# A change to a kernel

A Trainium2 kernel in raw Bass. Each change is traced through the code before it is run; then its result is given, and at the end why.

## The inputs

The reference program's inputs, by name, type and shape:

~~~text
x: float32 [100000, 128]
src: int32 [25000]
dst: int32 [25000]
edge_attr_50: float32 [25000, 50]
edge_weight: float32 [25000]
L0_gnn_W_n2m: float32 [128, 64]
L0_gnn_W_edge: float32 [50, 64]
L0_gnn_W_q: float32 [64, 64]
L0_gnn_b_q: float32 [64]
L0_gnn_W_k: float32 [64, 64]
L0_gnn_b_k: float32 [64]
L0_gnn_W_v: float32 [64, 64]
L0_gnn_b_v: float32 [64]
L0_gnn_W_e: float32 [64, 64]
L0_gnn_W_skip: float32 [64, 64]
L0_gnn_b_skip: float32 [64]
L0_gnn_W_beta: float32 [192, 1]
L0_gnn_W_m2n: float32 [64, 128]
L1_gnn_w1: float32 [128, 128]
L1_gnn_w2: float32 [128, 128]
L1_gnn_b: float32 [128]
~~~

## The kernel

This version passes the check below. Parts that the changes do not touch are left out, as marked.

~~~python
from contextlib import ExitStack
import concourse.bass as bass
from concourse import mybir
F32 = mybir.dt.float32
BF16 = mybir.dt.bfloat16
I32 = mybir.dt.int32
ALU = mybir.AluOpType
ACT = mybir.ActivationFunctionType
AX_X = mybir.AxisListType.X
P = 128
D = 128
DM = 64
R = 50
H = 4
C = DM // H
NJ = 4
GN = NJ * P
U = 4
EPS = 1e-5
TOP = 88.0
FAR = 1e38
NZ = 3
NP = 1
QSCALE = 1.0 / C ** 0.5
def wait(eng, sem, value):
    if not (isinstance(value, int) and value <= 0):
        eng.wait_ge(sem, value)
def live(k, lag, n):
    return not isinstance(k, int) or 0 <= k - lag < n
def back(k, u, it, lag):
    return k - lag, (u - lag) % U, it + (u - lag) // U
def uses(n, slot):
    return -(-(n - slot) // U)
def run_steps(eng, n, lag, step):
    first, whole = max(1, -(-lag // U)), (n - 1) // U
    for k in range(first * U):
        step(k, k % U, k // U)
    with eng.Fori(first, whole) as it:
        for u in range(U):
            step(it * U + u, u, it)
    for k in range(whole * U, n + lag):
        step(k, k % U, k // U)
def all_steps(n, lag, step):
    for k in range(n + lag):
        step(k, k % U, k // U)
def gnn_kernel(nc, x, xT, src, dst, ea, eaT, ew, w_n2mT, w_edgeT, w_q, b_q, w_k, b_k, w_v, b_v,
               w_e, w_skip, b_skip, w_beta, w_m2n, w_1, w_2, b_1, out):
    N = x.shape[0]
    E = src.shape[1]
    T = -(-E // (P * U)) * U
    EP = P * T
    G = -(-N // (GN * U)) * U
    assert G == T and G * GN - N < GN and EP - E < T
    VLAST = T - (EP - E)
# ... lines 55 to 57 left out
    GC = G1 + 8
    UV = 12
    h_tab = nc.dram_tensor("h_tab", (N, D), F32, kind="Internal").ap()
    h_two = nc.dram_tensor("h_two", (GC * GN, D), F32, kind="Internal").ap()
    hd_scr = nc.dram_tensor("hd_scr", (T2, P, 2 * D), F32, kind="Internal").ap()
    dst_tab = nc.dram_tensor("dst_s", (EP + 2, 1), I32, kind="Internal").ap()
    ea_s = nc.dram_tensor("ea_s", (EP, R), F32, kind="Internal").ap()
    ea_t = ea_s.rearrange("(p t) r -> p t r", p=P)
    eaT_s = nc.dram_tensor("eaT_s", (T2, R, 2 * P), F32, kind="Internal").ap()
    src_tab = nc.dram_tensor("src_s", (E, 1), I32, kind="Internal").ap()
    ew_tab = nc.dram_tensor("ew_s", (E, 1), F32, kind="Internal").ap()
    dst_s, src_s, ew_s = (tab.rearrange("n a -> a n") for tab in (dst_tab, src_tab, ew_tab))
    with ExitStack() as ctx:
        def sb(name, shape, dt=F32):
            return ctx.enter_context(nc.sbuf_tensor(name, shape, dt))
        def sem(name):
            return ctx.enter_context(nc.semaphore(name))
        pt = ctx.enter_context(nc.psum_tensor("pt", [P, 2, 512], F32))
        pk = ctx.enter_context(nc.psum_tensor("pk", [P, 2, 512], F32))
        pd = ctx.enter_context(nc.psum_tensor("pd", [P, 2, NJ, 256], F32))
        pd_bank = pd[:, :, :, :].rearrange("p s (b j) n -> p s b (j n)", b=2)
        big = sb("big", [P, D * (T + 1)])
        xT_two = big[:, :].rearrange("p (t n) -> p t n", t=T + 1)
# ... lines 81 to 85 left out
        def scan_part(first, n):
            return scan_buf[:, H * first:H * (first + n)].rearrange("p (h t) -> p h t", h=H)
# ... lines 88 to 109 left out
        oT_own = sb("oT_own", [P, P])
        oT = [ring_b[:, 0, :], ring_b[:, 1, :], oT_own[:, :]]
        hd2 = [ring_a[:, 0:2, :].rearrange("p a f -> p (a f)"), ring_a[:, 2:4, :].rearrange("p a f -> p (a f)"),
               ring_b[:, 2:4, :].rearrange("p a f -> p (a f)"), hd_own[:, :]]
# ... lines 114 to 123 left out
        idx2 = sb("idx2", [P, U, 2], I32)
        em = sb("em", [P, 2, NJ])
        ep = sb("ep", [P, 2, NJ])
        beta = sb("beta", [P, 2, NJ])
        stats = sb("stats", [P, U, NJ // 2, 2, 3])
        lv = sb("lv", [P, U, NJ // 2, 2])
        rs = sb("rs", [P, U, NJ // 2, 2])
        nb = sb("nb", [P, U, NJ // 2, 2])
        def rs_of(ju, i):
            return rs[:, ju, i // 2, i % 2:i % 2 + 1]
        def nb_of(ju, i):
            return nb[:, ju, i // 2, i % 2:i % 2 + 1]
        def mean_of(ju, i):
            return stats[:, ju, i // 2, i % 2, 1:2]
        ident = sb("ident", [P, P])
        a_kv = sb("a_kv", [P, 2 * DM])
        a_q = sb("a_q", [P, DM])
        b_kvq = sb("b_kvq", [P, 3 * DM])
        w_sx = sb("w_sx", [P, 2 * D + 1])
        r_o = sb("r_o", [P, 2, 2 * D + 1])
        r_c = sb("r_c", [DM, D + 1])
        ones3 = sb("ones3", [P, P], BF16)
        bias3 = sb("bias3", [P, 3 * D + 1], BF16)
        w1_sb = sb("w1_sb", [P, D])
        w2_sb = sb("w2_sb", [P, D])
        bias_x2 = bias3[:, 0:D + 1].rearrange("p (a n) -> p a n", a=1).to_broadcast([P, 2, D + 1])
        bias_z4 = bias3[:, 2 * D + 1:3 * D + 1].rearrange("p (a n) -> p a n", a=1).to_broadcast([P, NJ, D])
        n2mT = hpre[0:DM, 0, 0:D]
        kvq_w = hpre[0:DM, 0, D:D + 3 * DM]
        e_w = hpre[0:DM, 0, 320:384]
        skip_w = hpre[0:DM, 0, 384:448]
        edgeT = hpre[0:DM, 0, 448:448 + R]
        m2n_w = hpre[0:DM, 1, 0:D]
        beta_w = hpre[0:DM, 1, 128:131]
        bskip = hpre[0:DM, 1, 132:133]
        wnsT = hpre[0:DM, 1, 136:264]
        brow = hout_own[0:1, 0, 0:3 * D + 1]
        brow_r = hout_own[0:1, 1, 0:3 * D + 1]
        brow_b = val[0:1, 0, :, :].rearrange("p c t -> p (c t)")[:, 0:1200].bitcast(BF16)\
# ... lines 163 to 171 left out
        CH = EP // 8
# ... lines 173 to 188 left out
        S = {n: sem(n) for n in (
            "w_in", "fill_e", "pad_in", "ea_cp", "z_cp", "edge_in", "edge_in2", "padded", "id0", "id1", "fills", "gp_fill", "wprod", "wcopy",
            "rows", "r_o", "rows_in", "dsteps", "issued", "drops", "drop_in", "checked", "ordered",
            "g_all", "g_iota", "g_rank", "ranked", "g_one", "g_ea", "g_out", "g_back", "g_turn",
            "t_a", "xsT_a", "kv_a", "q_a", "v_a", "pr_a", "al_a",
            "mm_d1", "cl_d1", "em_d1", "ep_d1", "be_d1", "pre_d1", "bn_d1", "lv_d1", "rs_d1", "nb_d1", "na_d1",
            "sc", "sc_pe", "sc_act",
            "os_b1", "t_b1", "oT_b1", "mm_b1", "cl_b1", "em_b1", "xb_b1", "ep_b1", "be_b1", "pre_b1", "bn_b1",
            "lv_b1", "rs_b1", "h_b1", "na_b1",
            "h_cp", "agg_b2", "run_b2", "t_d2", "hT_d2", "mm_d2", "u_d2", "bn_d2", "lv_d2", "rs_d2", "out_d2", "na_d2",
# ... lines 199 to 204 left out
        UG = U + 2
        GL = U
        hs_in = [sem(f"hs_in{i}") for i in range(UG)]
        n0 = N - GN
        def node0(g):
            return n0 if isinstance(g, int) and g == G - 1 else g * GN
        def rows_of(tab, g):
            b = node0(g)
            if isinstance(b, int):
                return tab[b:b + GN, :].rearrange("(p j) f -> p (j f)", j=NJ)
            return tab[bass.ds(b, GN), :].rearrange("(p j) f -> p (j f)", j=NJ)
        def store_group(eng, tab, st, j, ju):
            if isinstance(j, int) and j == G - 1:
                for q in range(U):
                    eng.wait_ge(ring[st][q], last - (16 if q == ju else 0))
            eng.dma_start(rows_of(tab, j), hout[ju]).then_inc(ring[st][ju], 16)
        val_row = val[:, :, :, :].rearrange("p h c t -> p (h c t)")
        hv_in = [sem(f"hv_in{i}") for i in range(UV)]
        def h_rows(g):
            if g < G1:
                return xg[:, g % U, :]
            i = (g - G1) % UV
            return val_row[:, i * GN:(i + 1) * GN]
        def h_sem(g):
            return ring["hg_in"][g % U] if g < G1 else hv_in[(g - G1) % UV]
        def h_uses(g):
            return 16 * (g // U + 1) if g < G1 else 16 * ((g - G1) // UV + 1)
        def bank_of(g):
            return (g - G1 + 1) % 2 if g >= G1 else 0
        block = ctx.enter_context(nc.Block())
        @block.sync
        def _(sp):
# ... lines 237 to 254 left out
            for i in range(3):
                sp.dma_start(bias3[i:i + 1, :], brow_b[0:1, i, :]).then_inc(S["rows_in"], 16)
            sp.wait_ge(S["r_o"], 1)
            sp.dma_start(r_o[DM:P, 1, :], r_o[0:DM, 0, :]).then_inc(S["rows_in"], 16)
            sp.wait_ge(S["ea_cp"], 16)
            sp.wait_ge(S["ordered"], 1)
# ... lines 261 to 276 left out
            def load_h(g):
                if U <= g < G1:
                    sp.wait_ge(S["u_d2"], g - U + 1)
                elif g >= G1 + UV:
                    sp.wait_ge(S["u_d2"], g - UV + 1)
                if g == G1:
                    sp.wait_ge(S["os_b1"], T2)
                if g == GC:
                    for q in range(U):
                        sp.wait_ge(ring["h_sc"][q], 32 * uses(T2, q))
                sp.dma_start(h_rows(g), rows_of(h_two if g < GC else h_tab, g)).then_inc(h_sem(g), 16)
# ... lines 288 to 317 left out
        def _(gp):
            gp.memset(ident[:, :], 0.0).then_inc(S["id0"], 1)
            gp.wait_ge(S["id0"], 1)
            gp.affine_select(out=ident[:, :], in_=ident[:, :], compare_op=ALU.not_equal, fill=1.0, base=0,
                             pattern=[[-1, P]], channel_multiplier=1).then_inc(S["id1"], 1)
            gp.wait_ge(S["checked"], 1)
            unsorted = gp.value_load(drop_i, min_val=0, max_val=1)
            with gp.If(unsorted > 0):
# ... lines 326 to 369 left out
                with gp.Fori(0, T2) as q:
                    for i in range(2):
# ... lines 372 to 374 left out
                        gp.dma_start(eaT_s[bass.ds(q, 1), :, i * P:(i + 1) * P].rearrange("a r p -> p (a r)"),
                                     ea_in[:, 0, :], allow_slow_non_contiguous=True).then_inc(S["g_turn"], 16)
                        gp.wait_ge(S["g_turn"], q * 64 + (32 * i + 32))
                gp.wait_ge(S["g_back"], 7 * 16)
# ... lines 379 to 394 left out
            for k in range(T2):
# ... lines 396 to 398 left out
                for i in range(2):
                    gp.indirect_dma_start(out=h_tab[:, :],
                                          out_offset=bass.IndirectOffsetOnAxis(ap=sidx[:, 2 * k + i:2 * k + i + 1], axis=0),
                                          in_=hd2[u][:, i * D:(i + 1) * D], in_offset=None, bounds_check=top_row,
                                          oob_is_err=False).then_inc(ring["h_sc"][u], 16)
            for q in range(U):
                gp.wait_ge(ring["h_sc"][q], 32 * uses(T2, q))
# ... lines 406 to 409 left out
            for k in range(T + GL):
# ... lines 411 to 417 left out
                if j >= 0:
                    gp.wait_ge(hs_in[j % UG], 16 * (j // UG + 1))
                    gp.tensor_tensor(agg[:, j, :], agg[:, j, :], ew_t[:, j:j + 1].to_broadcast([P, D]),
                                     ALU.mult).then_inc(S["agg_b2"], 1)
            for q in range(U):
                gp.wait_ge(ring["z_st"][q], last)
            for k in range(T):
# ... lines 425 to 427 left out
                gp.indirect_dma_start(out=out[:, :],
                                      out_offset=bass.IndirectOffsetOnAxis(ap=sidx[:, k:k + 1], axis=0),
                                      in_=hout[q % U][:, i * D:(i + 1) * D], in_offset=None, bounds_check=top_row,
                                      oob_is_err=False).then_inc(ring["z_sc"][q % U], 16)
        @block.tensor
        def _(pe):
            pe.wait_ge(S["w_in"], 16 * 16)
            pe.matmul(pk[:, 0, 0:3 * DM], n2mT, kvq_w, start=True, stop=True).then_inc(S["wprod"], 1)
            pe.matmul(pk[0:R, 1, 0:DM], edgeT, e_w, start=True, stop=True).then_inc(S["wprod"], 1)
            pe.matmul(pt[0:DM, 0, 0:P], skip_w, n2mT, start=True, stop=True).then_inc(S["wprod"], 1)
            pe.wait_ge(S["wcopy"], 2)
            pe.matmul(pt[:, 1, 0:D + 1], wnsT, r_c[:, :], start=True, stop=True).then_inc(S["wprod"], 1)
            pe.matmul(pd[0:1, 0, 0, 0:D + 1], bskip, r_c[:, :], start=True, stop=True).then_inc(S["wprod"], 1)
            pe.wait_ge(S["wcopy"], 5)
            pe.wait_ge(S["rows_in"], 4 * 16)
            pe.wait_ge(S["id1"], 1)
            for k in range(T + 1):
                if k > 0:
# ... lines 446 to 451 left out
                    pe.matmul(pk[:, j % 2, 0:3 * DM], pair[:, j // 2 % 2, j % 2 * P:(j % 2 + 1) * P], b_kvq[:, :],
                              start=True, stop=False)
                    pe.matmul(pk[:, j % 2, 0:2 * DM], xT_two[:, j + 1, :], a_kv[:, :], start=False, stop=False)
                    pe.matmul(pk[:, j % 2, 2 * DM:3 * DM], xT_two[:, j, :], a_q[:, :], start=False, stop=True)\
                        .then_inc(S["kv_a"], 1)
                if k < T:
# ... lines 458 to 460 left out
                    if k > 1:
                        pe.wait_ge(S["xsT_a"], k - 1)
                    pe.transpose(pt[:, u % 2, 0:P], ring_b[:, u, :], ident[:, :])
                    pe.transpose(pt[:, u % 2, P:2 * P], ring_a[:, u, :], ident[:, :]).then_inc(S["t_a"], 1)
                    pe.wait_ge(ring["xgT_in"][u], 16 * (k // U + 1))
                    if k > 1:
                        pe.wait_ge(S["pre_d1"], k - 1)
                    for b in range(2):
                        pe.matmul(pd[:, u % 2, 2 * b:2 * b + 2, 0:D + 1], ones3[:, :], bias_x2,
                                  start=True, stop=False)
                        for j in (2 * b, 2 * b + 1):
                            mm = pe.matmul(pd[:, u % 2, j, 0:D + 1], xgT[:, u, j * P:(j + 1) * P], w_sx[:, 0:D + 1],
                                           start=False, stop=j % 2 == 1)
                    mm.then_inc(S["mm_d1"], 1)
            pe.wait_ge(S["sc"], 1)
            pe.transpose(pt[0:H, 0, 0:P], sum_a[:, 0:H], ident[:, :])
            pe.transpose(pt[0:H, 0, P:2 * P], sum_b[:, 0:H], ident[:, :]).then_inc(S["sc_pe"], 1)
            pe.wait_ge(S["sc"], 2)
            pe.transpose(pt[:, 1, 0:H], cumT[0:H, 0:P], ident[0:H, 0:H]).then_inc(S["sc_pe"], 1)
            pe.wait_ge(S["sc"], 4)
            pe.transpose(pt[0:DM + H, 0, 0:P], sum_a[:, 0:DM + H], ident[:, :])
            pe.transpose(pt[0:DM + H, 0, P:2 * P], sum_b[:, 0:DM + H], ident[:, :]).then_inc(S["sc_pe"], 1)
            pe.wait_ge(S["sc"], 5)
            pe.transpose(pt[:, 1, 0:DM + H], cumT[0:DM + H, 0:P], ident[0:DM + H, 0:DM + H]).then_inc(S["sc_pe"], 1)
            pe.wait_ge(S["sc"], 6)
            def b1_turn(k):
                pe.wait_ge(S["os_b1"], k + 1)
                if k > 0:
                    pe.wait_ge(S["oT_b1"], k)
                pe.transpose(pt[:, 1, 0:P], o3[:, k % 2, :], ident[:, :]).then_inc(S["t_b1"], 1)
            def b1_product(j):
                pe.wait_ge(S["oT_b1"], j + 1)
                if j > 1:
                    pe.wait_ge(S["pre_b1"], j - 1)
                for i in range(2):
                    o = pd_bank[:, j % 2, i, 0:2 * D + 1]
                    pe.matmul(o, ones3[:, :], bias3[:, 0:2 * D + 1], start=True, stop=False)
                    pe.matmul(o, xdT_all[:, 2 * j + i, :], w_sx[:, :], start=False, stop=False)
                    mm = pe.matmul(o, oT[j % 3], r_o[:, i, :], start=False, stop=True)
                mm.then_inc(S["mm_b1"], 1)
            def d2_turn(g):
                pe.wait_ge(h_sem(g), h_uses(g))
                if g == G1:
                    pe.wait_ge(S["oT_b1"], T2)
                elif 0 < g <= G1 + 1:
                    pe.wait_ge(S["hT_d2"], g if g < G1 else g - 1)
                elif g > 0:
                    pe.wait_ge(S["hT_d2"], g - 1)
                for i in range(NJ):
                    mm = pe.transpose(pt[:, bank_of(g), i * P:(i + 1) * P], h_rows(g)[:, i * D:(i + 1) * D], ident[:, :])
                mm.then_inc(S["t_d2"], 1)
            def d2_product(g):
                pe.wait_ge(S["hT_d2"], g + 1)
                if g > 1:
                    pe.wait_ge(S["u_d2"], g - 1)
                pe.matmul(pk[:, g % 2, :].rearrange("p (j f) -> p j f", j=NJ), ones3[:, :], bias_z4,
                          start=True, stop=False)
                for i in range(NJ):
                    mm = pe.matmul(pk[:, g % 2, i * D:(i + 1) * D], xgT[:, g % 2, i * P:(i + 1) * P],
                                   w1_sb[:, :], start=False, stop=i == NJ - 1)
                mm.then_inc(S["mm_d2"], 1)
            b1_turn(0)
            b1_turn(1)
# ... lines 524 to 536 left out
            pe.wait_ge(S["sc"], 7)
            pe.transpose(pt[:, 0, 0:P], sum_a, ident[:, :])
            pe.transpose(pt[:, 0, P:2 * P], sum_b, ident[:, :]).then_inc(S["sc_pe"], 1)
            pe.wait_ge(S["sc"], 8)
            pe.transpose(pt[:, 1, 0:D], cumT[:, 0:P], ident[:, :]).then_inc(S["sc_pe"], 1)
            for k in range(T4 + 1):
                if k < T4:
# ... lines 544 to 547 left out
                    for i in range(NJ):
                        pe.transpose(pd_bank[:, u, 0, i * P:(i + 1) * P], xg[:, k % U, i * D:(i + 1) * D], ident[:, :])
                    pe.wait_ge(S["ag_c"], k + 1)
                    for i in range(NJ):
                        mm = pe.transpose(pd_bank[:, u, 1, i * P:(i + 1) * P], agg[:, NJ * k + i, :], ident[:, :])
                    mm.then_inc(S["t_c"], 1)
                if k > 0:
                    j = k - 1
                    pe.wait_ge(S["tc_c"], j + 1)
                    if j > 1:
                        pe.wait_ge(S["u_c"], j - 1)
                    pe.matmul(pk[:, j % 2, :].rearrange("p (j f) -> p j f", j=NJ), ones3[:, :], bias_z4,
                              start=True, stop=False)
                    for i in range(NJ):
                        o = pk[:, j % 2, i * D:(i + 1) * D]
                        pe.matmul(o, xgT[:, j % 2, i * P:(i + 1) * P], w1_sb[:, :], start=False, stop=False)
                        mm = pe.matmul(o, xgT[:, 2 + j % 2, i * P:(i + 1) * P], w2_sb[:, :], start=False,
                                       stop=i == NJ - 1)
                    mm.then_inc(S["mm_c"], 1)
        def inv_std(act, spread, per, log_v, r, mv_sem, lv_sem, rs_sem, j):
            wait(act, mv_sem, j + 1)
            act.activation(log_v, spread, ACT.Ln, bias=eps_c[:, 0:1], scale=per).then_inc(lv_sem, 1)
            wait(act, lv_sem, j + 1)
            act.activation(r, log_v, ACT.Exp, scale=-0.5).then_inc(rs_sem, 1)
        def exp_minus(act, e, logit, cl_sem, em_sem, j):
            act.activation(e, logit, ACT.Relu, bias=top_c[:, 0:1]).then_inc(cl_sem, 1)
            wait(act, cl_sem, j + 1)
            act.activation(e, e, ACT.Exp, bias=top_c[:, 0:1], scale=-1.0).then_inc(em_sem, 1)
        eps_c = sb("eps_c", [P, 1])
        top_c = sb("top_c", [P, 1])
        @block.scalar
        def _(act):
            loads = [(n2mT, w_n2mT), (kvq_w[:, 0:DM], w_k), (kvq_w[:, DM:2 * DM], w_v),
                     (kvq_w[:, 2 * DM:3 * DM], w_q), (e_w, w_e), (skip_w, w_skip), (edgeT, w_edgeT),
                     (m2n_w, w_m2n), (beta_w, w_beta), (bskip, b_skip),
                     (b_kvq[R:R + 1, 0:DM], b_k), (b_kvq[R:R + 1, DM:2 * DM], b_v),
                     (b_kvq[R:R + 1, 2 * DM:3 * DM], b_q), (brow[0:1, 2 * D + 1:3 * D + 1], b_1),
                     (w1_sb[:, :], w_1), (w2_sb[:, :], w_2)]
            act.wait_ge(S["fills"], 1)
            for to, of in loads:
                act.dma_start(to, of).then_inc(S["w_in"], 16)
            act.dma_start(ea_s[E:EP, :], zrows).then_inc(S["z_cp"], 16)
            act.dma_start(eaT_s[:, :, :].rearrange("q r n -> (q r) n"), eaT[:, :, :].rearrange("q r n -> (q r) n"))\
                .then_inc(S["ea_cp"], 16)
            act.preload_act_table_set("natural_log_exp_and_others")
            act.wait_ge(S["wprod"], 1)
            act.activation(a_kv[:, :], pk[:, 0, 0:2 * DM], ACT.Copy)
            act.activation(a_q[:, :], pk[:, 0, 2 * DM:3 * DM], ACT.Copy)
            act.wait_ge(S["wprod"], 2)
            act.activation(b_kvq[0:R, 0:DM], pk[0:R, 1, 0:DM], ACT.Copy)
            act.activation(b_kvq[0:R, DM:2 * DM], pk[0:R, 1, 0:DM], ACT.Copy)
            act.wait_ge(S["wprod"], 3)
            act.activation(wnsT, pt[0:DM, 0, 0:P], ACT.Copy).then_inc(S["wcopy"], 1)
            act.wait_ge(S["wprod"], 4)
            act.activation(w_sx[:, 0:D + 1], pt[:, 1, 0:D + 1], ACT.Copy).then_inc(S["wcopy"], 1)
            act.wait_ge(S["id1"], 1)
            act.activation(w_sx[:, D + 1:2 * D + 1], ident[:, :], ACT.Copy).then_inc(S["wcopy"], 1)
            def scale_rows(ju, n, first=0):
                for i in range(first, n):
                    ins = act.activation(hout[ju][:, i * D:(i + 1) * D], hpre[:, ju, i * D:(i + 1) * D],
                                         ACT.Identity, bias=nb_of(ju, i), scale=rs_of(ju, i))
                return ins
            act.wait_ge(S["z_cp"], 16)
            def step_a(k, u, it):
                if live(k, 1, T):
                    j, ju, _ = back(k, u, it, 1)
                    wait(act, S["kv_a"], j + 1)
                    wait(act, S["pr_a"], j - 1)
                    kv = pk[:, ju % 2, DM:2 * DM].rearrange("p (h c) -> p h c", h=H)
                    vo = val[:, :, :, j] if isinstance(j, int) else \
                        val[:, :, :, bass.ds(j, 1)].rearrange("p h c a -> p h (c a)")
                    act.activation(vo, kv, ACT.Copy).then_inc(S["v_a"], 1)
                    act.activation(q_sb[:, ju % 2, :], pk[:, ju % 2, 2 * DM:3 * DM], ACT.Copy).then_inc(S["q_a"], 1)
                if live(k, 0, T):
                    wait(act, S["t_a"], k + 1)
                    wait(act, S["kv_a"], k)
                    act.activation((xT_two[:, k:k + 2, :] if isinstance(k, int) else xT_two[:, bass.ds(k, 2), :])
                                   .rearrange("p a n -> p (a n)"), pt[:, u % 2, 0:2 * P], ACT.Copy)\
                        .then_inc(S["xsT_a"], 1)
                    wait(act, S["mm_d1"], k + 1)
                    wait(act, S["pre_d1"], k - 1)
                    exp_minus(act, em[:, u % 2, :], pd[:, u % 2, :, D], S["cl_d1"], S["em_d1"], k)
                if live(k, 3, T):
                    g, gu, itg = back(k, u, it, 3)
                    wait(act, S["nb_d1"], g + 1)
                    wait(act, ring["h_st"][gu], 16 * itg)
                    scale_rows(gu, NJ - 1)
                if live(k, 1, T):
                    wait(act, S["bn_d1"], j + 1)
                    act.activation(lv[:, ju, :, :], stats[:, ju, :, :, 2], ACT.Ln, bias=eps_c[:, 0:1], scale=1.0 / D)\
                        .then_inc(S["lv_d1"], 1)
                if live(k, 3, T):
                    scale_rows(gu, NJ, NJ - 1).then_inc(S["na_d1"], 1)
                if live(k, 1, T):
                    wait(act, S["lv_d1"], j + 1)
                    act.activation(rs[:, ju, :, :], lv[:, ju, :, :], ACT.Exp, scale=-0.5).then_inc(S["rs_d1"], 1)
                if live(k, 4, T):
                    g, gu, _ = back(k, u, it, 4)
                    wait(act, S["na_d1"], g + 1)
                    store_group(act, h_tab, "h_st", g, gu)
            all_steps(T, 4, step_a)
            act.wait_ge(S["sc"], 3)
            act.activation(decay[:, :, :], decay[:, :, :], ACT.Exp).then_inc(S["sc_act"], 1)
            act.activation(alpha[:, :, :], alpha[:, :, :], ACT.Exp).then_inc(S["sc_act"], 1)
            def b1_evict(k):
                act.wait_ge(S["t_b1"], k + 1)
                if k > 2:
                    act.wait_ge(S["mm_b1"], k - 2)
                act.activation(oT[k % 3], pt[:, 1, 0:P], ACT.Copy).then_inc(S["oT_b1"], 1)
            def b1_gate(j):
                act.wait_ge(S["mm_b1"], j + 1)
                if j > 1:
                    act.wait_ge(S["pre_b1"], j - 1)
                exp_minus(act, em[:, j % 2, 0:2], pd_bank[:, j % 2, :, D], S["cl_b1"], S["em_b1"], j)
                act.activation(pair[:, j % 2, :].rearrange("p (i f) -> p i f", i=2),
                               pd_bank[:, j % 2, :, D + 1:2 * D + 1], ACT.Copy).then_inc(S["xb_b1"], 1)
            def b1_rows(j):
                ju = j % U
                act.wait_ge(S["h_b1"], j + 1)
                if j >= U:
                    act.wait_ge(ring["h_sc"][ju], 32 * (j // U))
                    act.wait_ge(ring["hd_st"][ju], 16 * (j // U))
                for i in range(NP):
                    ins = act.activation(hd2[ju][:, i * D:(i + 1) * D], hpre_b[:, ju, i * D:(i + 1) * D],
                                         ACT.Identity, bias=nb_b[:, ju, i:i + 1], scale=rs_b[:, ju, i:i + 1])
                ins.then_inc(S["na_b1"], 1)
            def d2_evict(g):
                act.wait_ge(S["t_d2"], g + 1)
                if g > 1:
                    act.wait_ge(S["mm_d2"], g - 1)
                act.activation(xgT[:, g % 2, :], pt[:, bank_of(g), :], ACT.Copy).then_inc(S["hT_d2"], 1)
            def d2_rows(g):
                act.wait_ge(S["out_d2"], g + 1)
                if g >= U:
                    act.wait_ge(ring["z_st"][g % U], 16 * (g // U))
                scale_rows(g % U, NZ).then_inc(S["na_d2"], 1)
            def d2_store(g):
                act.wait_ge(S["na_d2"], g + 1)
                store_group(act, out, "z_st", g, g % U)
            def d2_spread(g):
                inv_std(act, stats[:, g % U, :, :, 2], 1.0 / D, lv[:, g % U, :, :], rs[:, g % U, :, :],
                        S["bn_d2"], S["lv_d2"], S["rs_d2"], g)
# ... lines 690 to 720 left out
            for k in range(T4 + 3):
# ... lines 722 to 725 left out
                if k < T4:
                    u = k % 2
                    act.wait_ge(S["t_c"], k + 1)
                    if k > 1:
                        act.wait_ge(S["mm_c"], k - 1)
                    act.activation(xgT[:, u, :], pd_bank[:, u, 0, :], ACT.Copy)
                    act.activation(xgT[:, 2 + u, :], pd_bank[:, u, 1, :], ACT.Copy).then_inc(S["tc_c"], 1)
        @block.vector
        def _(dve):
            chain = [0]
            s_ch = sem("chain")
            def link(ins):
                chain[0] += 1
                ins.then_inc(s_ch, 1)
                dve.wait_ge(s_ch, chain[0])
            dve.memset(pad_i[0:1, 0:P - 1], N)
            dve.memset(pad_i[0:1, P - 1:P], -1).then_inc(S["padded"], 1)
            dve.memset(brow, 0.0)
            dve.memset(zrows, 0.0)
            dve.memset(b_kvq[:, :], 0.0).then_inc(S["fills"], 1)
            dve.memset(s_int, 0)
            dve.memset(ew_t[:, :], 0.0).then_inc(S["fill_e"], 1)
            dve.memset(bias3[:, :], 0.0)
            dve.memset(eps_c[:, :], EPS)
            dve.memset(top_c[:, :], TOP)
            dve.memset(r_o[:, :, :], 0.0)
            dve.memset(pair[:, :, :], 1.0)
            dve.memset(ones3[:, :], 1.0)
            link(dve.memset(ones_t[:, :], 1.0))
            dve.wait_ge(S["edge_in"], 7 * 16)
            link(dve.tensor_tensor(drop, d_int[0], d_int[1], ALU.is_lt))
            dve.reduce_max(drop_p, drop, AX_X).then_inc(S["drops"], 1)
            dve.wait_ge(S["w_in"], 16 * 16)
            dve.tensor_copy(r_c[:, 0:D], m2n_w)
            dve.tensor_copy(r_o[0:DM, 0, D + 1:2 * D + 1], m2n_w)
            dve.tensor_scalar(r_o[0:DM, 0, 0:D], m2n_w, -1.0, None, ALU.mult)
            dve.tensor_tensor(r_o[0:DM, 0, D:D + 1], beta_w[:, 0:1], beta_w[:, 2:3], ALU.add).then_inc(S["r_o"], 1)
            dve.tensor_tensor(r_c[:, D:D + 1], beta_w[:, 1:2], beta_w[:, 2:3], ALU.subtract).then_inc(S["wcopy"], 1)
            dve.wait_ge(S["drop_in"], 16)
            dve.reduce_max(drop_i, drop_row, AX_X).then_inc(S["checked"], 1)
            dve.wait_ge(S["checked"], 1)
            dve.wait_ge(S["wprod"], 5)
            link(dve.tensor_copy(brow[0:1, 0:D + 1], pd[0:1, 0, 0, 0:D + 1]))
            link(dve.tensor_copy(brow_b[0:1, 0, :], brow))
            link(dve.tensor_tensor(brow_r, brow, brow_b[0:1, 0, :], ALU.subtract))
            link(dve.tensor_copy(brow_b[0:1, 1, :], brow_r))
            link(dve.tensor_tensor(brow, brow_r, brow_b[0:1, 1, :], ALU.subtract))
            dve.tensor_copy(brow_b[0:1, 2, :], brow).then_inc(S["rows"], 1)
            unsorted = dve.value_load(drop_i, min_val=0, max_val=1)
            with dve.If(unsorted > 0):
                dve.wait_ge(S["g_all"], 16)
                dve.wait_ge(S["g_iota"], 2)
                dve.tensor_copy(dst_all, dst_all.bitcast(I32)).then_inc(S["g_rank"], 1)
                dve.tensor_copy(jrow, jrow.bitcast(I32)).then_inc(S["g_rank"], 1)
                dve.tensor_copy(eidx, eidx.bitcast(I32)).then_inc(S["g_rank"], 1)
                dve.tensor_copy(d_f[0], d_int[0]).then_inc(S["g_rank"], 1)
                dve.memset(rank, 0.0).then_inc(S["g_rank"], 1)
                done = 5
                dve.wait_ge(S["g_rank"], done)
                for c in range(EP // CH):
                    some = dst_all[:, c * CH:(c + 1) * CH]
                    with dve.Fori(0, T) as t:
                        own, me = d_f[0][:, bass.ds(t, 1)], eidx[:, bass.ds(t, 1)]
                        dve.tensor_scalar(hits, jrow, me, None, ALU.is_lt).then_inc(S["g_rank"], 1)
                        dve.wait_ge(S["g_rank"], t * 4 + (done + 1))
                        dve.scalar_tensor_tensor(out=hits, in0=some, scalar=own, in1=hits, op0=ALU.is_equal,
                                                 op1=ALU.mult).then_inc(S["g_rank"], 1)
                        dve.wait_ge(S["g_rank"], t * 4 + (done + 2))
                        dve.scalar_tensor_tensor(out=hits, in0=some, scalar=own, in1=hits, op0=ALU.is_lt,
                                                 op1=ALU.add).then_inc(S["g_rank"], 1)
                        dve.wait_ge(S["g_rank"], t * 4 + (done + 3))
                        dve.reduce_sum(part[:, bass.ds(t, 1)], hits, AX_X).then_inc(S["g_rank"], 1)
                        dve.wait_ge(S["g_rank"], t * 4 + (done + 4))
                    done += 4 * T
                    dve.tensor_tensor(rank, rank, part, ALU.add).then_inc(S["g_rank"], 1)
                    dve.tensor_scalar(eidx, eidx, -float(CH), None, ALU.add).then_inc(S["g_rank"], 1)
                    done += 2
                    dve.wait_ge(S["g_rank"], done)
                dve.tensor_copy(rank_i, rank).then_inc(S["g_rank"], 1)
                dve.wait_ge(S["g_rank"], done + 1)
                dve.tensor_scalar(rank1_i, rank, 1.0, None, ALU.add).then_inc(S["ranked"], 1)
            dve.wait_ge(S["ordered"], 1)
            for i in range(2):
                dve.tensor_copy(d_f[i], d_int[i])
            link(dve.tensor_copy(d_f[2], d_int[2]))
            dve.tensor_copy(gidx[:, :, 0], s_int)
            dve.tensor_scalar(clip, d_f[0], float(N - 1), None, ALU.min)
            dve.tensor_tensor(nend, d_f[0], d_f[2], ALU.is_equal)
            link(dve.tensor_tensor(same[:, :], d_f[0], d_f[1], ALU.is_equal))
            dve.tensor_copy(gidx[:, :, 1], clip)
            dve.tensor_scalar(far[:, :], same[:, :], -1.0, FAR, ALU.add, ALU.mult)
            link(dve.scalar_tensor_tensor(out=d_f[1], in0=nend, scalar=float(N), in1=d_f[0], op0=ALU.mult, op1=ALU.add))
            dve.tensor_copy(sidx[:, :], d_f[1])
            dve.tensor_tensor_scan(pfar[:, :], far[:, :], far[:, :], 0.0, ALU.min, ALU.min)\
                .then_inc(S["dsteps"], 1)
            dve.tensor_copy(em[:, 0, 0:1], ones_t[:, 0:1]).then_inc(S["wcopy"], 1)
            def pair_stats(ju, pairs):
                for i in range(pairs):
                    two = hpre[:, ju, 2 * i * D:2 * (i + 1) * D].rearrange("p (j f) -> p f j", j=2)
                    ins = dve.bn_stats(stats[:, ju, i, :, :].rearrange("p j s -> p (j s)"), two)
                return ins
            def neg_mean(ju, pairs):
                return dve.scalar_tensor_tensor(out=nb[:, ju, 0:pairs, :], in0=stats[:, ju, 0:pairs, :, 1],
                                                scalar=-1.0, in1=rs[:, ju, 0:pairs, :], op0=ALU.mult, op1=ALU.mult)
            def normalise(to, pieces, ju, n, first=0):
                for i in range(first, n):
                    ins = dve.tensor_scalar(to(i), pieces(i), mean_of(ju, i), rs_of(ju, i),
                                            ALU.subtract, ALU.mult)
                return ins
            def step_a(k, u, it):
                if live(k, 1, T):
                    j, ju, _ = back(k, u, it, 1)
                    wait(dve, S["q_a"], j + 1)
                    dve.scalar_tensor_tensor(out=prod[:, ju % 2, :], in0=pk[:, ju % 2, 0:DM], scalar=QSCALE,
                                             in1=q_sb[:, ju % 2, :], op0=ALU.mult, op1=ALU.mult).then_inc(S["pr_a"], 1)
                if live(k, 0, T):
                    wait(dve, S["em_d1"], k + 1)
                    dve.tensor_scalar(ep[:, u % 2, :], em[:, u % 2, :], 1.0, None, ALU.add).then_inc(S["ep_d1"], 1)
                if live(k, 1, T):
                    wait(dve, S["pr_a"], j + 1)
                    ao = alpha[:, :, j:j + 1] if isinstance(j, int) else alpha[:, :, bass.ds(j, 1)]
                    dve.reduce_sum(ao, prod[:, ju % 2, :].rearrange("p (h c) -> p h c", h=H), AX_X)\
                        .then_inc(S["al_a"], 1)
                if live(k, 0, T):
                    wait(dve, S["ep_d1"], k + 1)
                    dve.reciprocal(beta[:, u % 2, :], ep[:, u % 2, :]).then_inc(S["be_d1"], 1)
                if live(k, 0, T):
                    wait(dve, ring["xg_in"][u], 16 * (it + 1))
                    wait(dve, S["na_d1"], k - U + 1)
                    wait(dve, S["be_d1"], k + 1)
                    for i in range(NJ):
                        ins = dve.scalar_tensor_tensor(
                            out=hpre[:, u, i * D:(i + 1) * D], in0=pd[:, u % 2, i, 0:D],
                            scalar=beta[:, u % 2, i:i + 1], in1=xg[:, u, i * D:(i + 1) * D],
                            op0=ALU.mult, op1=ALU.add)
                    ins.then_inc(S["pre_d1"], 1)
                if live(k, 2, T):
# ... lines 863 to 872 left out
            for h in range(H):
                ins = dve.tensor_tensor_scan(rmax[:, h, 1:T + 1], far[:, :], alpha[:, h, :], -FAR, ALU.add, ALU.max)
            link(ins)
            dve.tensor_copy(sum_a[:, 0:H], rmax[:, :, T])
# ... lines 877 to 879 left out
            link(dve.tensor_copy(keepT[0:H, :], pt[0:H, 0, P:2 * P]))
            dve.tensor_tensor_scan(cumT[0:H, 1:P + 1], keepT[0:H, :], pt[0:H, 0, 0:P], -FAR, ALU.add, ALU.max)\
                .then_inc(S["sc"], 1)
            dve.wait_ge(S["sc_pe"], 2)
            dve.tensor_copy(carm[:, :], pt[:, 1, 0:H])
            link(dve.tensor_copy(rmax[:, :, 0], pt[:, 1, 0:H]))
            for h in range(H):
                ins = dve.scalar_tensor_tensor(out=rmax[:, h, 1:T + 1], in0=pfar[:, :], scalar=carm[:, h:h + 1],
                                               in1=rmax[:, h, 1:T + 1], op0=ALU.add, op1=ALU.max)
            link(ins)
            dve.tensor_tensor(alpha[:, :, :], alpha[:, :, :], rmax[:, :, 1:T + 1], ALU.subtract)
            link(dve.tensor_tensor(decay[:, :, :], rmax[:, :, 0:T], rmax[:, :, 1:T + 1], ALU.subtract))
            dve.tensor_tensor(decay[:, :, :], decay[:, :, :],
                              far[:, :].rearrange("p (a t) -> p a t", a=1).to_broadcast([P, H, T]), ALU.add)\
                .then_inc(S["sc"], 1)
            dve.wait_ge(S["sc_act"], 1)
            for q in range(U):
                dve.wait_ge(ring["h_st"][q], last)
            for h in range(H):
                dve.tensor_tensor_scan(cdec[:, h, :], decay[:, h, :], ones_t[:, :], 1.0, ALU.mult, ALU.mult)
            dve.wait_ge(S["sc_act"], 2)
            for h in range(H):
                dve.tensor_tensor_scan(rden[:, h, :], decay[:, h, :], alpha[:, h, :], 0.0, ALU.mult, ALU.add)
            for h in range(H):
                vh = val[:, h, :, :]
                ins = dve.tensor_tensor(vh, vh, alpha[:, h, :].rearrange("p (a t) -> p a t", a=1)
                                        .to_broadcast([P, C, T]), ALU.mult)
            link(ins)
            for h in range(H):
                for c in range(C):
                    ins = dve.tensor_tensor_scan(val[:, h, c, :], decay[:, h, :], val[:, h, c, :], 0.0, ALU.mult, ALU.add)
            link(ins)
            dve.tensor_copy(sum_a[:, 0:DM].rearrange("p (h c) -> p h c", h=H), val[:, :, :, T - 1])
# ... lines 913 to 919 left out
            dve.tensor_tensor_scan(cumT[0:DM + H, 1:P + 1], keepT[0:DM + H, :], pt[0:DM + H, 0, 0:P], 0.0,
                                   ALU.mult, ALU.add).then_inc(S["sc"], 1)
            dve.wait_ge(S["sc_pe"], 4)
            link(dve.tensor_copy(carn[:, :], pt[:, 1, 0:DM + H]))
            for h in range(H):
                ins = dve.scalar_tensor_tensor(out=rden[:, h, :], in0=cdec[:, h, :], scalar=carn[:, DM + h:DM + h + 1],
                                               in1=rden[:, h, :], op0=ALU.mult, op1=ALU.add)
            link(ins)
            dve.reciprocal(alpha[:, :, :], rden[:, :, :])
# ... lines 929 to 936 left out
            def b1_gather_o(k):
                if k > 1:
                    dve.wait_ge(S["t_b1"], k - 1)
                dve.tensor_tensor(o3[:, k % 2, :].rearrange("p (i h c) -> p h c i", i=2, h=H),
                                  val[:, :, :, 2 * k:2 * k + 2],
                                  alpha[:, :, 2 * k:2 * k + 2].rearrange("p h (a i) -> p h a i", a=1)
                                  .to_broadcast([P, H, C, 2]), ALU.mult).then_inc(S["os_b1"], 1)
            def b1_mix(j):
                ju = j % U
                dve.wait_ge(S["em_b1"], j + 1)
                dve.tensor_scalar(ep[:, j % 2, 0:2], em[:, j % 2, 0:2], 1.0, None, ALU.add).then_inc(S["ep_b1"], 1)
                dve.wait_ge(S["ep_b1"], j + 1)
                dve.reciprocal(beta[:, j % 2, 0:2], ep[:, j % 2, 0:2]).then_inc(S["be_b1"], 1)
                dve.wait_ge(S["xb_b1"], j + 1)
                if j >= U:
# ... lines 952 to 962 left out
            def b1_rows(j):
                ju = j % U
                dve.wait_ge(S["rs_b1"], j + 1)
                dve.scalar_tensor_tensor(out=nb_b[:, ju, :], in0=stats_b[:, ju, :, 1], scalar=-1.0, in1=rs_b[:, ju, :],
                                         op0=ALU.mult, op1=ALU.mult)
                if j >= U:
                    dve.wait_ge(ring["h_sc"][ju], 32 * (j // U))
                    dve.wait_ge(ring["hd_st"][ju], 16 * (j // U))
                for i in range(NP, 2):
                    ins = dve.tensor_scalar(hd2[ju][:, i * D:(i + 1) * D], hpre_b[:, ju, i * D:(i + 1) * D],
                                            stats_b[:, ju, i, 1:2], rs_b[:, ju, i:i + 1], ALU.subtract, ALU.mult)
                ins.then_inc(S["h_b1"], 1)
            def run_sum(t):
                dve.wait_ge(S["agg_b2"], t + 1)
                if t > 1:
                    dve.wait_ge(S["run_b2"], t - 1)
                if t > 0:
                    dve.scalar_tensor_tensor(out=agg[:, t, :], in0=agg[:, t - 1, :], scalar=same[:, t:t + 1],
                                             in1=agg[:, t, :], op0=ALU.mult, op1=ALU.add).then_inc(S["run_b2"], 1)
            def d2_relu(j):
                ju = j % U
                if j >= U:
                    dve.wait_ge(S["out_d2"], j - U + 1)
                    dve.wait_ge(S["na_d2"], j - U + 1)
                dve.wait_ge(S["mm_d2"], j + 1)
                dve.wait_ge(h_sem(j), h_uses(j))
                dve.scalar_tensor_tensor(out=hpre[:, ju, :], in0=pk[:, j % 2, :], scalar=0.0, in1=h_rows(j),
                                         op0=ALU.max, op1=ALU.add).then_inc(S["u_d2"], 1)
            def d2_rows(g):
                gu = g % U
                dve.wait_ge(S["rs_d2"], g + 1)
                neg_mean(gu, NJ // 2)
                if g >= U:
                    dve.wait_ge(ring["z_st"][gu], 16 * (g // U))
                normalise(lambda i: hout[gu][:, i * D:(i + 1) * D],
                          lambda i: hpre[:, gu, i * D:(i + 1) * D], gu, NJ, NZ).then_inc(S["out_d2"], 1)
            def d2_stats(j):
                dve.wait_ge(S["u_d2"], j + 1)
                pair_stats(j % U, NJ // 2).then_inc(S["bn_d2"], 1)
# ... lines 1002 to 1044 left out
            for k in range(T4 + 3):
# ... lines 1046 to 1052 left out
                if 0 <= j < T4:
# ... lines 1054 to 1057 left out
                    dve.scalar_tensor_tensor(out=hpre[:, j % U, :], in0=pk[:, j % 2, :], scalar=0.0,
                                             in1=xg[:, j % U, :], op0=ALU.max, op1=ALU.add).then_inc(S["u_c"], 1)
                if g >= 0:
                    dve.wait_ge(S["rs_c"], g + 1)
# ... lines 1062 to 1070 left out
_OUT = ((100000, 128), "float32")
def kernel(**inputs):
# ... lines 1073 to 1098 left out
    args = {k: nc.dram_tensor(f"in_{k}", v.shape, _mybir.dt.from_np(v.dtype), kind="ExternalInput").ap()
            for k, v in arrays.items()}
    out = nc.dram_tensor("out_z", _OUT[0], _mybir.dt.from_np(_np.dtype(_OUT[1])), kind="ExternalOutput").ap()
# ... lines 1102 to 1105 left out
~~~

## The check

Each version is built for the chip and then run in the instruction-level simulator with its race detector on. The run must end, and the outputs must be finite and agree with the reference within bounds. A version can fail by a data race, a semaphore race, a deadlock, NaN or inf, wrong values, a read of memory that it has not written, or a refusal by the build. The simulator fills memory that was never written with NaN and refuses most reads of bytes that still belong to an earlier tile.

## Change 1, to the kernel above

~~~diff
--- before.py
+++ after.py
@@ -140,7 +140,7 @@
         a_q = sb("a_q", [P, DM])
         b_kvq = sb("b_kvq", [P, 3 * DM])
         w_sx = sb("w_sx", [P, 2 * D + 1])
-        r_o = sb("r_o", [P, 2, 2 * D + 1])
+        r_o = sb("r_o", [P, 2, D + 1])
         r_c = sb("r_c", [DM, D + 1])
         ones3 = sb("ones3", [P, P], BF16)
         bias3 = sb("bias3", [P, 3 * D + 1], BF16)
@@ -496,7 +496,7 @@
                     o = pd_bank[:, j % 2, i, 0:2 * D + 1]
                     pe.matmul(o, ones3[:, :], bias3[:, 0:2 * D + 1], start=True, stop=False)
                     pe.matmul(o, xdT_all[:, 2 * j + i, :], w_sx[:, :], start=False, stop=False)
-                    mm = pe.matmul(o, oT[j % 3], r_o[:, i, :], start=False, stop=True)
+                    mm = pe.matmul(pd_bank[:, j % 2, i, 0:D + 1], oT[j % 3], r_o[:, i, :], start=False, stop=True)
                 mm.then_inc(S["mm_b1"], 1)
             def d2_turn(g):
                 pe.wait_ge(h_sem(g), h_uses(g))
@@ -569,8 +569,8 @@
             act.activation(log_v, spread, ACT.Ln, bias=eps_c[:, 0:1], scale=per).then_inc(lv_sem, 1)
             wait(act, lv_sem, j + 1)
             act.activation(r, log_v, ACT.Exp, scale=-0.5).then_inc(rs_sem, 1)
-        def exp_minus(act, e, logit, cl_sem, em_sem, j):
-            act.activation(e, logit, ACT.Relu, bias=top_c[:, 0:1]).then_inc(cl_sem, 1)
+        def exp_minus(act, e, logit, sign, cl_sem, em_sem, j):
+            act.activation(e, logit, ACT.Relu, bias=top_c[:, 0:1], scale=sign).then_inc(cl_sem, 1)
             wait(act, cl_sem, j + 1)
             act.activation(e, e, ACT.Exp, bias=top_c[:, 0:1], scale=-1.0).then_inc(em_sem, 1)
         eps_c = sb("eps_c", [P, 1])
@@ -600,8 +600,6 @@
             act.activation(wnsT, pt[0:DM, 0, 0:P], ACT.Copy).then_inc(S["wcopy"], 1)
             act.wait_ge(S["wprod"], 4)
             act.activation(w_sx[:, 0:D + 1], pt[:, 1, 0:D + 1], ACT.Copy).then_inc(S["wcopy"], 1)
-            act.wait_ge(S["id1"], 1)
-            act.activation(w_sx[:, D + 1:2 * D + 1], ident[:, :], ACT.Copy).then_inc(S["wcopy"], 1)
             def scale_rows(ju, n, first=0):
                 for i in range(first, n):
                     ins = act.activation(hout[ju][:, i * D:(i + 1) * D], hpre[:, ju, i * D:(i + 1) * D],
@@ -626,7 +624,7 @@
                         .then_inc(S["xsT_a"], 1)
                     wait(act, S["mm_d1"], k + 1)
                     wait(act, S["pre_d1"], k - 1)
-                    exp_minus(act, em[:, u % 2, :], pd[:, u % 2, :, D], S["cl_d1"], S["em_d1"], k)
+                    exp_minus(act, em[:, u % 2, :], pd[:, u % 2, :, D], -1.0, S["cl_d1"], S["em_d1"], k)
                 if live(k, 3, T):
                     g, gu, itg = back(k, u, it, 3)
                     wait(act, S["nb_d1"], g + 1)
@@ -658,7 +656,7 @@
                 act.wait_ge(S["mm_b1"], j + 1)
                 if j > 1:
                     act.wait_ge(S["pre_b1"], j - 1)
-                exp_minus(act, em[:, j % 2, 0:2], pd_bank[:, j % 2, :, D], S["cl_b1"], S["em_b1"], j)
+                exp_minus(act, em[:, j % 2, 0:2], pd_bank[:, j % 2, :, D], 1.0, S["cl_b1"], S["em_b1"], j)
                 act.activation(pair[:, j % 2, :].rearrange("p (i f) -> p i f", i=2),
                                pd_bank[:, j % 2, :, D + 1:2 * D + 1], ACT.Copy).then_inc(S["xb_b1"], 1)
             def b1_rows(j):
@@ -756,15 +754,18 @@
             link(dve.tensor_tensor(drop, d_int[0], d_int[1], ALU.is_lt))
             dve.reduce_max(drop_p, drop, AX_X).then_inc(S["drops"], 1)
             dve.wait_ge(S["w_in"], 16 * 16)
-            dve.tensor_copy(r_c[:, 0:D], m2n_w)
-            dve.tensor_copy(r_o[0:DM, 0, D + 1:2 * D + 1], m2n_w)
-            dve.tensor_scalar(r_o[0:DM, 0, 0:D], m2n_w, -1.0, None, ALU.mult)
-            dve.tensor_tensor(r_o[0:DM, 0, D:D + 1], beta_w[:, 0:1], beta_w[:, 2:3], ALU.add).then_inc(S["r_o"], 1)
-            dve.tensor_tensor(r_c[:, D:D + 1], beta_w[:, 1:2], beta_w[:, 2:3], ALU.subtract).then_inc(S["wcopy"], 1)
+            dve.tensor_scalar(r_c[:, 0:D], m2n_w, -1.0, None, ALU.mult)
+            dve.tensor_copy(r_o[0:DM, 0, 0:D], m2n_w)
+            dve.scalar_tensor_tensor(out=r_o[0:DM, 0, D:D + 1], in0=beta_w[:, 0:1], scalar=-1.0, in1=beta_w[:, 2:3],
+                                     op0=ALU.mult, op1=ALU.subtract).then_inc(S["r_o"], 1)
+            dve.tensor_tensor(r_c[:, D:D + 1], beta_w[:, 2:3], beta_w[:, 1:2], ALU.subtract).then_inc(S["wcopy"], 1)
             dve.wait_ge(S["drop_in"], 16)
             dve.reduce_max(drop_i, drop_row, AX_X).then_inc(S["checked"], 1)
             dve.wait_ge(S["checked"], 1)
             dve.wait_ge(S["wprod"], 5)
+            dve.wait_ge(S["id1"], 1)
+            dve.tensor_tensor(w_sx[:, D + 1:2 * D + 1], ident[:, :], pt[:, 1, 0:D], ALU.subtract).then_inc(S["wcopy"], 1)
+            dve.tensor_scalar(brow[0:1, D + 1:2 * D + 1], pd[0:1, 0, 0, 0:D], -1.0, None, ALU.mult)
             link(dve.tensor_copy(brow[0:1, 0:D + 1], pd[0:1, 0, 0, 0:D + 1]))
             link(dve.tensor_copy(brow_b[0:1, 0, :], brow))
             link(dve.tensor_tensor(brow_r, brow, brow_b[0:1, 0, :], ALU.subtract))
@@ -840,7 +841,8 @@
                                              in1=q_sb[:, ju % 2, :], op0=ALU.mult, op1=ALU.mult).then_inc(S["pr_a"], 1)
                 if live(k, 0, T):
                     wait(dve, S["em_d1"], k + 1)
-                    dve.tensor_scalar(ep[:, u % 2, :], em[:, u % 2, :], 1.0, None, ALU.add).then_inc(S["ep_d1"], 1)
+                    dve.tensor_scalar(ep[:, u % 2, :], em[:, u % 2, :], -1.0, -1.0, ALU.mult, ALU.add)\
+                        .then_inc(S["ep_d1"], 1)
                 if live(k, 1, T):
                     wait(dve, S["pr_a"], j + 1)
                     ao = alpha[:, :, j:j + 1] if isinstance(j, int) else alpha[:, :, bass.ds(j, 1)]
~~~

### Trace

1. The hunks, in order.
 - `r_o` shrinks from `[P, 2, 257]` to `[P, 2, 129]`.
 - The last matmul of `b1_product` writes `pd_bank[..., 0:D + 1]` only.
 - `exp_minus` gains `sign`, used as `scale`. The d1 call passes -1.0 and the b1 call passes 1.0.
 - ScalarE loses its `id1` wait and the copy of `ident` into `w_sx[:, 129:257]`, with one `wcopy` increment.
 - VectorE builds `r_c` negated and `r_o` with new signs.
 - VectorE gains a wait on `id1`, a write of `w_sx[:, 129:257]` from `ident` and `pt[:, 1, 0:D]` with a `wcopy` increment, and a write of `brow[0:1, 129:257]` from `pd`.
 - `ep` in d1 becomes `em * -1 + -1`.

2. Shapes of `r_o`. The printed uses are `memset(r_o[:, :, :])`, the DMA `r_o[DM:P, 1, :]` from `r_o[0:DM, 0, :]`, and the matmul operand `r_o[:, i, :]`. Each takes the new width of 129. The DVE writes cover `0:D` and `D:D + 1` of rows 0..63, slot 0. The memset covers rows 64..127 of slot 0 and rows 0..63 of slot 1, and the DMA fills rows 64..127 of slot 1. The output slice is 129 wide, so the shapes agree.

3. Algebra of b1. Let s be the skip projection of x, o the projected attention row, L the old logit. The old columns were s - o, L and x + o, and the result was x + o + sigmoid(L)(s - o).
 - New `r_c` is -m2n with column b2 - b1, so `w_sx[:, 0:129]` yields -s and the negated skip part of L.
 - New `r_o` adds +o in columns 0..127. Column 128 gets `beta0 * -1 - beta2`, the negation of beta0 + beta2.
 - The columns are therefore o - s and -L. Columns 129..256 come from `ident - (-S)`, giving x + s.
 - With `sign` 1.0, em = exp(L), ep = 1 + em (b1_mix keeps its `tensor_scalar`), beta = sigmoid(-L) = 1 - sigmoid(L).
 - The result is x + s + (1 - sigmoid(L))(o - s), which expands to the old expression.
 The multiply-add of b1_mix is left out, but the diff does not touch it.

4. Algebra of d1. `pd[..., 0:D]` is -s and column D is -L. With scale -1.0 the Relu sees L + TOP, so em = exp(-L). ep = -(1 + em), and beta = -sigmoid(L). `pd * beta + xg` gives s·sigmoid(L) + x, as before. The clamp holds em at exp(88) at most, and its negation is finite too.

5. Bias row. `bskip` times `r_c` yields the negated bias in `pd[0:1, 0, 0, 0:129]`. `brow[0:129]` takes it as is, which matches negated columns. `brow[129:257]` takes its negative, the positive skip bias that x + s needs. `b_1` stays at 257..384. The three-term bf16 split reads all of `brow`, so the new part reaches `bias3` and the b1 bias matmul of width 257.

6. Is the new `brow` write finished before `tensor_copy(brow_b[0:1, 0, :], brow)`? It carries no increment, but the linked copy behind it does, and DVE then waits on `chain`. The Trainium skill (TensorE page) calls the VectorE queue strict FIFO. The same shape carries `d_f[0]` and `d_f[1]` into their readers behind the linked `d_f[2]`. The increment on the later instruction, followed by its wait, closes this question.

7. The accumulation group in `pd_bank`. The first matmul has start=True over 257 columns, the second adds over 257, and the third adds over 129. Columns 129..256 thus receive bias plus x(I + S) and never a stop=True matmul. Could a reader be refused? In the d1 loop `stop=j % 2 == 1` leaves the even j columns without a stop of their own, and they are read after `mm_d1`; the flag therefore acts for the bank here. The PSUM page of the Trainium skill also says `last_mm` has no observable effect. Data completion is covered by `mm_b1` on the last matmul.

8. `wcopy` counts. Before: r_c, wnsT, w_sx low, w_sx ident, em copy, five in all. After: r_c (DVE), wnsT (ACT), w_sx low (ACT), w_sx high (DVE), em copy (DVE), again five. PE `wait_ge(S["wcopy"], 2)` can be met only by r_c and wnsT, because ACT's next increment needs `wprod` 4 and DVE's needs `wprod` 5, both after that wait. `wait_ge(S["wcopy"], 5)` needs all five, so `pt` and `pd` are not overwritten until both `w_sx` writers have finished.

9. Deadlock. DVE now waits on `id1`. GpSimd issues the memset and `affine_select` before its own wait on `checked`, and DVE raises `checked` before the new wait. No cycle results. ScalarE's lost wait guarded only its read of `ident`, and no later printed ScalarE line reads `ident`.

10. Legality of the new operands. `tensor_tensor(w_sx, ident, pt)` has one SBUF and one PSUM input. The `brow` op reads one PSUM row on partition 0 and writes partition 0. The `scalar_tensor_tensor` for `r_o` works on [64, 1] columns from partition 0, at matching partitions. `w_in` was waited on earlier, so `beta_w` is loaded.

11. Is `pt[:, 1, 0:D]` written before DVE reads it? Matmul 4 writes it, and DVE waits for `wprod` 5 on PE, whose matmuls complete in program order. It is written.

12. Who else touches bank `pt[:, 1]` at that time? ScalarE reads `pt[:, 1, 0:D + 1]` from `wprod` 4 onwards, and DVE reads the same bank once `wprod` 5 holds. No wait orders the two. The PSUM page of the Trainium skill says a ScalarE read and a VectorE read of one bank and quadrant collide on silicon. The values are not at risk in a happens-before sense, since both only read. In time, ScalarE starts one matmul earlier and reads 129 columns. DVE must also see matmul 5 complete, plus `checked`, which lies behind a DMA. Overlap is possible but narrow. Whether the detector treats two reads as a conflict is not settled by the printed lines. This hazard stays open.

13. Weighing. Algebra, shapes, counts and order close. The only open item is the unordered pair of reads in `pt` bank 1, which is possible rather than certain and involves no write. The riskiest new access is DVE's read of `pt[:, 1, 0:D]`; its data is secured by `dve.wait_ge(S["wprod"], 5)` and its later overwrite by PE's `wait_ge(S["wcopy"], 5)`. The forecast is a pass, with a PSUM bank conflict as the main alternative.

Verdict before the run: it passes the check (chance of passing: 73 in 100).

### Result

The version failed with a data race.

~~~text
PsumBankConflict: PSUM bank conflict (core 0): DVE READ(pt) and the earlier Activation READ(pt) both use PSUM bank 1, partitions 0-31, and nothing orders them: the earlier instruction is Activation instruction #24 and engine DVE is only synchronized with Activation instructions through #23.
Prior Instruction I-13969 : ACT Activation wait:S[wprod]>=4 out=[dt.float32@w_sx_set:[[257, 128], [1, 129]]] in=[dt.float32@pt_set+512:[[1024, 128], [1, 129]], 0, 1, 0] func=ActivationFunctionType.Copy  update:S[wcopy]++1
Current Instruction I-23490 : DVE TensorTensor wait:S[id1]>=1 out=[dt.float32@w_sx_set+129:[[257, 128], [1, 128]]] in=[dt.float32@ident_set:[[128, 128], [1, 128]], dt.float32@pt_set+512:[[1024, 128], [1, 128]]] op=AluOpType.subtract  update:S[wcopy]++1
~~~

## Trying a fix

Step 12 found this fault: the `pt` bank 1 conflict is ACT #24, the `w_sx` low copy behind `wprod` 4, against the `ident` subtraction the change gave DVE, synchronized only through #23. DVE needs `wcopy` 3, reachable only from `r_c`, `wnsT` and that copy.

~~~diff
--- before.py
+++ after.py
@@ -765,4 +765,5 @@
             dve.wait_ge(S["wprod"], 5)
             dve.wait_ge(S["id1"], 1)
+            dve.wait_ge(S["wcopy"], 3)
             dve.tensor_tensor(w_sx[:, D + 1:2 * D + 1], ident[:, :], pt[:, 1, 0:D], ALU.subtract).then_inc(S["wcopy"], 1)
             dve.tensor_scalar(brow[0:1, D + 1:2 * D + 1], pd[0:1, 0, 0, 0:D], -1.0, None, ALU.mult)
~~~

Counts 4 and 5 of `wcopy` come from DVE after the new wait, so 3 proves that ScalarE has left `pt` bank 1. No cycle arises: ScalarE's copy needs only `wprod` 4, and PE reaches that at `wcopy` 2. PE's later wait for 5 is unchanged. The remaining risk is a second fault in left-out lines, such as the end of `b1_mix`; the printed algebra and counts close. Chance of passing: 90 in 100.

The patched version passed the check.

The run confirms that waiting for `wcopy` 3 closes the reported conflict, and no second fault showed; the patched version was not run on a chip. The patch cures the fault: VectorE still reads `pt[:, 1, 0:D]`, now after ScalarE's copy has completed. It gives up any overlap of that copy with the `w_sx` high write and the `brow` chain queued behind it. No part of the change is lost.

## Why change 1 failed

The deciding rule comes from the PSUM page of the Trainium skill: two engines in one bank and quadrant at once collide, reads against reads included. Before the change, no printed VectorE line read `pt` there, so ScalarE's copy had the bank to itself until PE's wait on the full `wcopy` count.

A chip would be harmed on any run where the two reads overlap: such reads raise a collision error and mostly return some wrong elements. How often they would overlap here was not measured.

The trace in hindsight. Step 12 found the exact pair and then weighed it wrongly. "The values are not at risk in a happens-before sense, since both only read" contradicts the page it cites, where colliding readers mostly get wrong data. "Whether the detector treats two reads as a conflict is not settled" left open what that page, which counts reads against reads as a collision, made the likelier reading.

Step 13 then called the item "possible rather than certain". Overlap in time is only possible, but the missing order is there on every schedule: `dve.wait_ge(S["wprod"], 5)` reaches ScalarE only through PE's wait on `wcopy` 2, before the low `w_sx` copy. Step 8 had already listed the increments that could have shown this, and that a wait for 3 was free to take.

Step 6 cites FIFO order, which alone does not prove completion. The VectorE page warns that a same-engine read after write can be stale. What supports the step is the linked copy in between and its wait. The count of five in step 8 holds.

To carry over. When a change adds a PSUM read or moves one to another engine, follow its waits to every other engine's access of that bank and quadrant, readers included. A wait on the producing matmul does not by itself order two consumers.
